# A change to a kernel

A Trainium2 kernel in Tile for eight cores. Each change is traced through the code before it is run; then its result is given, and at the end why.

## The inputs

From the reference program:

~~~python
kernel_name = 'mk_seq_postln_d1_jaxref_r4_3b8f8a'
~~~

The reference program's inputs, by name, type and shape, before any split over the cores:

~~~text
L0_attn_hidden_states: bfloat16 [8, 512, 512]
L0_attn_in_proj_w: bfloat16 [2048, 512]
L0_attn_conv_w: bfloat16 [1024, 4]
L0_attn_conv_b: bfloat16 [1024]
L0_attn_x_proj_w: bfloat16 [64, 1024]
L0_attn_dt_proj_w: bfloat16 [1024, 32]
L0_attn_dt_proj_b: bfloat16 [1024]
L0_attn_A_log: bfloat16 [1024, 16]
L0_attn_D: bfloat16 [1024]
L0_attn_out_proj_w: bfloat16 [512, 1024]
L0_ffn_gate_w: bfloat16 [8, 512]
L0_ffn_expert_w: bfloat16 [8, 512, 512]
L0_ffn_expert_b: bfloat16 [8, 512]
~~~

## The kernel

This version passes the check below. Parts that the changes do not touch are left out, as marked.

~~~python
from concourse import mybir
import concourse.bass as bass
F32 = mybir.dt.float32
BF = mybir.dt.bfloat16
FH = mybir.dt.float16
AF = mybir.ActivationFunctionType
ALU = mybir.AluOpType
AX = ("core_a", "core_b", "hbm")
T = 128
NCH = 4
M = 8
NS = 16
NG = NCH * M * 4
NPE = 8
def input_shard_spec():
    return {
        "L0_attn_hidden_states": (AX, None, None),
        "L0_ffn_expert_w": (AX, None, None),
        "L0_attn_out_proj_w": (None, AX),
    }
def kernel(tc, ins, outs):
    nc = tc.nc
    PS = bass.MemoryType.PSUM
    g = {k.split("_", 2)[2] if k.startswith("L0_attn") or k.startswith("L0_ffn") else k: v for k, v in ins.items()}
    hid, w_in, conv_w, conv_b = g["hidden_states"], g["in_proj_w"], g["conv_w"], g["conv_b"]
    w_x, w_dt, b_dt, A_log, D_, w_o = g["x_proj_w"], g["dt_proj_w"], g["dt_proj_b"], g["A_log"], g["D"], g["out_proj_w"]
    gate_w, ew, eb = g["gate_w"], g["expert_w"], g["expert_b"]
    out = outs[0]
    groups = [list(range(8))]
    from contextlib import ExitStack
    with ExitStack() as st:
        pool = lambda name, bufs, **k: st.enter_context(tc.tile_pool(name=name, bufs=bufs, **k))
        cst = pool("cst", 1)
        stg = pool("stg", 2)
        wk = pool("wk", 2)
        wk1 = pool("wk1", 1)
        wk3 = pool("wk3", 3)
        dr = pool("dr", 2, space=bass.MemoryType.DRAM)
        pA = pool("pA", 1, space=PS)
        pB = pool("pB", 2, space=PS)
        pY = pool("pY", 1, space=PS)
        pM = pool("pM", 4, space=PS)
        st.enter_context(tc.manual_schedule(engines=None))
        x_sb = cst.tile([128, NCH, 512], BF, name="x_sb")
        ident = cst.tile([128, 128], BF, name="ident")
        identh = cst.tile([128, 128], FH, name="identh")
        ones = cst.tile([128, T], BF, name="ones")
        cw16 = cst.tile([128, M, 5], BF, name="cw16")
        cw = cst.tile([128, M, 5], F32, name="cw")
        smallw = wk3.tile([128, 2048], BF, name="h")
        xpn = smallw[:, 0:1024]
        dtn = smallw[:, 1024:2048].rearrange("p (m k) -> p m k", m=M)
        al = cst.tile([128, M, NS], BF, name="al")
        A32 = cst.tile([128, M, NS], F32, name="A32")
        D16 = cst.tile([128, M], BF, name="D16")
        gwn = wk3.tile([128, 512], BF, name="te")
        ebp = cst.tile([128, 512], BF, name="ebp")
        bias1 = cst.tile([128, 1], F32, name="bias1")
        g16 = cst.tile([128, 128], BF, name="g16")
        wT = cst.tile([128, 4, 2048], BF, name="wT")
        wall = cst.tile([128, 8, 5, 512], BF, name="wall")
        Dw = cst.tile([128, M, 5, 128], BF, name="Dw")
        DA = cst.tile([128, M, NPE, 128], BF, name="DA")
        DD = cst.tile([128, M, 128], BF, name="DD")
        xpT = cst.tile([128, M, 128], BF, name="xpT")
        dtT = cst.tile([128, 1024], BF, name="dtT")
        gwT = cst.tile([128, 4, 128], BF, name="gwT")
        hl = cst.tile([128, M, NS], BF, name="hl")
        NDA = 8
        dAb = [cst.tile([128, 4, T], F32, name=f"dA{i}") for i in range(NDA)]
        py4 = pY.tile([128, 4, T], F32, name="py4")
        wxs = stg.tile([128, 8, 512], BF, name="stg")
        wzs = stg.tile([128, 8, 512], BF, name="stg")
        nc.sync.dma_start(out=x_sb[:, 0, :], in_=hid[0, 0:128, :])
        def ld_wx(i):
            nc.sync.dma_start(out=wxs[:, 2 * i:2 * i + 2, :], in_=w_in[256 * i:256 * i + 256, :].rearrange("(m p) k -> p m k", p=128))
# ... lines 77 to 103 left out
        def pmt(dt=F32, shape=(4, 128)):
            if wide[0]:
                alt[0] = (alt[0] + 1) % 7
                p, nm = [(pM, "pm"), (pB, "pb"), (pM, "pm"), (pA, "pa"), (pM, "pm"), (pB, "pb"), (pM, "pm")][alt[0]]
                return p.tile([128, *shape], dt, name=nm)
            return pM.tile([128, *shape], dt, name="pm")
        wide = [True]
        def acopy(d, s):
            nc.scalar.copy(d, s)
        def vcopy(d, s):
            nc.vector.tensor_copy(d, s)
        def transpose4(dst, srcs, ev, dt=BF):
            p = pmt(dt)
            for j, s in enumerate(srcs):
                nc.tensor.transpose(p[:, j, :], s, (ident if dt == BF else identh)[:])
            ev(dst, p[:])
        def load_exp_ln(sid=6):
            nc.scalar.add_instruction(mybir.InstLoadActFuncSet(name=nc.get_next_instruction_name(), act_func_set_id=sid, engine=mybir.EngineType.Activation))
        def prep_w(half, m, ev):
            src = wzs if half else wxs
            mm = half * 8 + m
            transpose4(wT[:, :, mm * 128:(mm + 1) * 128], [src[:, m, kt * 128:(kt + 1) * 128] for kt in range(4)], ev)
        def prep_Dw(hf):
            for m, k in [(m, k) for m in range(hf * 4, hf * 4 + 4) for k in range(4)] + [(m, 4) for m in range(hf * 4, hf * 4 + 4)]:
                if True:
                    nc.vector.tensor_scalar(out=Dw[:, m, k, :], in0=ident[:], scalar1=cw[:, m, k:k + 1], scalar2=None, op0=ALU.mult)
        def prep_Dw_p(hf):
            sl = slice(hf * 4, hf * 4 + 4)
            nc.gpsimd.tensor_tensor(out=Dw[:, sl], in0=ident[:].unsqueeze(1).unsqueeze(1).to_broadcast([128, 4, 5, 128]),
                                    in1=cw16[:, sl].unsqueeze(3).to_broadcast([128, 4, 5, 128]), op=ALU.mult)
        def prep_xpT(hf, ev):
            transpose4(xpT[:, hf * 4:hf * 4 + 4, :], [xpn[:, (hf * 4 + j) * 128:(hf * 4 + j + 1) * 128] for j in range(4)], ev)
        def prep_dtT(hf, ev):
            transpose4(dtT[:, hf * 512:(hf + 1) * 512].rearrange("p (j d) -> p j d", j=4), [dtn[:, hf * 4 + j, :] for j in range(4)], ev)
        def prep_DA_v(m):
            for i in range(NPE):
                n = i + 4 * (i // 4)
                nc.vector.tensor_scalar(out=DA[:, m, i, :], in0=ident[:], scalar1=A32[:, m, n:n + 1], scalar2=None, op0=ALU.mult)
        def prep_DA_p(m):
            for i in range(2):
                nc.gpsimd.tensor_tensor(out=DA[:, m, 4 * i:4 * i + 4, :], in0=ident[:].unsqueeze(1).to_broadcast([128, 4, 128]),
                                        in1=A32[:, m, 8 * i:8 * i + 4].unsqueeze(2).to_broadcast([128, 4, 128]), op=ALU.mult)
        def prep_DD():
            nc.gpsimd.tensor_tensor(out=DD[:], in0=ident[:].unsqueeze(1).to_broadcast([128, M, 128]),
                                    in1=D16[:].unsqueeze(2).to_broadcast([128, M, 128]), op=ALU.mult)
        own = {}
        def own_load():
            own["n"] = stg.tile([128, 8, 512], BF, name="stg")
            nc.sync.dma_start(out=own["n"][:, 0:4, :], in_=ew[0].rearrange("(a p) k -> p a k", p=128))
            nc.sync.dma_start(out=own["n"][:, 4, :].rearrange("p (a k) -> p a k", a=4), in_=w_o[:, :].rearrange("(a p) k -> p a k", p=128))
            nc.sync.dma_start(out=ebp[0:8, :], in_=eb[:, :])
            own["t"] = stg.tile([128, 8, 512], BF, name="stg")
        def own_T(i):
            n, t = own["n"], own["t"]
            if i < 4:
                srcs = [n[:, a, i * 128:(i + 1) * 128] for a in range(4)]
            else:
                srcs = [n[:, 4, a * 128:(a + 1) * 128] for a in range(4)]
            transpose4(t[:, i, :].rearrange("p (a o) -> p a o", a=4), srcs, vcopy)
        def own_send():
            with tc.collective(replica_groups=groups, shared_outs=[wall[:]], sems=1) as cc:
                (recv,) = cc.sems
                inc = cc.remote_dma_broadcast_einops(wall[:], own["t"][:, 0:5, :], remote_sem=recv, repeat="R p a f -> S p R a f")
                cc.wait_inc(recv, inc, acquire=[wall[:]])
        def prep_gate():
            transpose4(gwT[:], [gwn[:, kt * 128:(kt + 1) * 128] for kt in range(4)], acopy)
        S = [dict() for _ in range(NCH)]
        def pro_xT(c):
            s = S[c]
            s["xT"] = wk.tile([128, 4, T], BF, name="xT")
            transpose4(s["xT"][:], [x_sb[:, c, kt * 128:(kt + 1) * 128] for kt in range(4)], acopy)
            s["xin"] = wk.tile([128, M, 3 + T], FH, name="xin")
            if c == 0:
                nc.gpsimd.memset(s["xin"][:, :, 0:3], 0.0)
            else:
                nc.gpsimd.tensor_copy(s["xin"][:, :, 0:3], S[c - 1]["xin"][:, :, T:T + 3])
        def mm_w(c, p, j, m):
            for kt in range(4):
                nc.tensor.matmul(p[:, j, :], wT[:, kt, m * 128:(m + 1) * 128], S[c]["xT"][:, kt, :], start=(kt == 0), stop=(kt == 3))
        def pro_in(c, i, ev=acopy):
            s = S[c]
            if i % 2 == 0:
                s["pin"] = pmt()
            p = s["pin"]
            for j in (2 * (i % 2), 2 * (i % 2) + 1):
                mm_w(c, p, j, (i // 2) * 4 + j)
            if i % 2:
                hf = i // 2
                ev(s["xin"][:, hf * 4:hf * 4 + 4, 3:3 + T], p[:])
        def pro_conv(c, i):
            s = S[c]
            if i % 2 == 0:
                s["pc", i // 2] = pmt()
            p = s["pc", i // 2]
            for j in (2 * (i % 2), 2 * (i % 2) + 1):
                m = (i // 2) * 4 + j
                for k in range(4):
                    nc.tensor.matmul(p[:, j, :], Dw[:, m, k, :], s["xin"][:, m, k:k + T], start=(k == 0), stop=False)
                nc.tensor.matmul(p[:, j, :], Dw[:, m, 4, :], ones[:], start=False, stop=True)
        def pro_z(c, i):
            s = S[c]
            if i % 2 == 0:
                s["pz", i // 2] = pmt()
            for j in (2 * (i % 2), 2 * (i % 2) + 1):
                mm_w(c, s["pz", i // 2], j, 8 + (i // 2) * 4 + j)
            if i == 0:
                s["sz"] = wk.tile([128, M, T], FH, name="sz")
            if i % 2:
                hf = i // 2
                acopy(s["sz"][:, hf * 4:hf * 4 + 4, :], s["pz", hf][:])
        def silu_x(c, hf):
            s = S[c]
            if hf == 0:
                s["xc"] = wk.tile([128, M, T], FH, name="xc")
            nc.scalar.activation(s["xc"][:, hf * 4:hf * 4 + 4, :], s["pc", hf][:], AF.Silu)
        def silu_z(c):
            sz = S[c]["sz"]
            nc.scalar.activation(sz[:], sz[:], AF.Silu)
        def pro_silu(c):
            silu_x(c, 0)
            silu_x(c, 1)
            silu_z(c)
            load_exp_ln()
        def pro_xp(c):
            s = S[c]
            xc = s["xc"]
            p = pmt(F32, (512,))
            for m in range(M):
                nc.tensor.matmul(p[:, 0:T], xpT[:, m, :], xc[:, m, :], start=(m == 0), stop=(m == M - 1))
            for m in range(M):
                nc.tensor.matmul(p[:, T:T + NS], xc[:, m, :], xpT[:, m, 96:112], start=(m == 0), stop=(m == M - 1))
            s["dtC"] = wk.tile([128, T], BF, name="dtC")
            s["BT"] = wk.tile([128, NS], F32, name="BT")
            if c == 0:
                nc.vector.tensor_scalar(out=s["dtC"][:], in0=p[:, 0:T], scalar1=bias1[:], scalar2=None, op0=ALU.add)
                nc.vector.tensor_copy(s["BT"][:], p[:, T:T + NS])
            else:
                nc.scalar.activation(s["dtC"][:], p[:, 0:T], AF.Identity, bias=bias1[:])
                nc.scalar.copy(s["BT"][:], p[:, T:T + NS])
            cd = dr.tile([NS, T], BF, name="cd")
            nc.sync.dma_start(out=cd[:], in_=s["dtC"][64:80, :])
            s["Cb"] = wk.tile([128, NS, T], BF, name="Cb")
            nc.sync.dma_start(out=s["Cb"][:], in_=cd[:].partition_broadcast(128))
        def pro_Bd(c, q):
            s = S[c]
            if q == 0:
                s["Bd"] = wk.tile([128, NS, T], BF, name="Bd")
            if c == 0:
                for n in range(4 * q, 4 * q + 4):
                    nc.vector.tensor_scalar(out=s["Bd"][:, n, :], in0=ident[:], scalar1=s["BT"][:, n:n + 1], scalar2=None, op0=ALU.mult)
            else:
                nc.gpsimd.tensor_tensor(out=s["Bd"][:, 4 * q:4 * q + 4, :], in0=ident[:].unsqueeze(1).to_broadcast([128, 4, 128]),
                                        in1=s["BT"][:, 4 * q:4 * q + 4].unsqueeze(2).to_broadcast([128, 4, 128]), op=ALU.mult)
        def pro_dt(c, hf):
            s = S[c]
            if hf == 0:
                s["dl"] = wk.tile([128, M, T], BF, name="dl")
            p = pmt()
            for j in range(4):
                m = hf * 4 + j
                nc.tensor.matmul(p[:, j, :], dtT[:, m * 128:(m + 1) * 128], s["dtC"][:], start=True, stop=True)
            a = wk.tile([128, 4, T], F32, name="spa")
            nc.scalar.activation(a[:], p[:], AF.Abs)
            nc.scalar.activation(a[:], a[:], AF.Exp, scale=-1.0)
            nc.scalar.activation(a[:], a[:], AF.Ln, bias=1.0)
            s["spp", hf] = (p, a)
        def pro_sp(c, hf):
            s = S[c]
            p, a = s["spp", hf]
            sl = slice(hf * 4, hf * 4 + 4)
            nc.vector.scalar_tensor_tensor(out=s["dl"][:, sl, :], in0=p[:], scalar=0.0, in1=a[:], op0=ALU.max, op1=ALU.add)
            u = wk.tile([128, 4, T], BF, name="u")
            nc.vector.tensor_tensor(out=u[:], in0=s["dl"][:, sl, :], in1=s["xc"][:, sl, :], op=ALU.mult)
            s["u", hf] = u
        def pro_u(c, hf):
            s = S[c]
            if hf == 0:
                s["uT"] = wk.tile([128, 1024], BF, name="uT")
            transpose4(s["uT"][:, hf * 512:(hf + 1) * 512].rearrange("p (j d) -> p j d", j=4), [s["u", hf][:, j, :] for j in range(4)], acopy)
        def pro_da0(c):
            s = S[c]
            e = wk1.tile([128, M, NS], F32, name="e0")
            nc.gpsimd.tensor_tensor(out=e[:], in0=A32[:], in1=s["dl"][:, :, 0:1].to_broadcast([128, M, NS]), op=ALU.mult)
            s["da0"] = wk1.tile([128, M, NS], F32, name="da0")
            nc.scalar.activation(s["da0"][:], e[:], AF.Exp)
        gt = {}
        def on_pe(G):
            return G % 2 == 0
        def g_pa(G):
            c, m, q = G // 32, (G // 4) % 8, G % 4
            s = S[c]
            pa = pA.tile([128, 4, T], F32, name="pa")
            for j in range(4):
                nc.tensor.matmul(pa[:, j, :], DA[:, m, 2 * q + j, :], s["dl"][:, m, :], start=True, stop=True)
            s["pa", m, q] = pa
        def g_exp(G):
            c, m, q = G // 32, (G // 4) % 8, G % 4
            dA = dAb[G % NDA]
            if on_pe(G):
                nc.scalar.activation(dA[:, :, 1:], S[c]["pa", m, q][:, :, 1:], AF.Exp)
            else:
                for j in range(4):
                    n = 4 * q + j
                    nc.scalar.activation(dA[:, j, 1:], S[c]["dl"][:, m, 1:], AF.Exp, scale=A32[:, m, n:n + 1])
        def g_pb(G):
            c, m, q = G // 32, (G // 4) % 8, G % 4
            s = S[c]
            pb = pB.tile([128, 4, T], F32, name="pb")
            nc.tensor.matmul(pb[:].rearrange("p a t -> p (a t)"), s["uT"][:, m * 128:(m + 1) * 128],
                             s["Bd"][:, 4 * q:4 * q + 4, :].rearrange("p a t -> p (a t)"), start=True, stop=(c == 0))
            if c > 0:
                nc.tensor.matmul(pb[:, :, 0], ident[:], gt[c, m][:, 4 * q:4 * q + 4], start=False, stop=True)
            s["pb", m, q] = pb
        def g_gt(c, m):
            if 0 < c < NCH:
                gt[c, m] = wk3.tile([128, NS], BF, name="gt")
                nc.gpsimd.tensor_tensor(out=gt[c, m][:], in0=S[c]["da0"][:, m, :], in1=hl[:, m, :], op=ALU.mult)
        def g_scan(G):
            c, m, q = G // 32, (G // 4) % 8, G % 4
            s = S[c]
            if q == 0:
                s["h", m] = wk3.tile([128, NS, T], BF, name="h")
            nc.vector.tensor_tensor_scan(s["h", m][:, 4 * q:4 * q + 4, :].rearrange("p a t -> p (a t)"),
                                         dAb[G % NDA][:].rearrange("p a t -> p (a t)"), s["pb", m, q][:].rearrange("p a t -> p (a t)"),
                                         0.0, ALU.mult, ALU.add)
        def g_prod(G):
            c, m, q = G // 32, (G // 4) % 8, G % 4
            s = S[c]
            h = s["h", m]
            pr = wk3.tile([128, 8, T], BF, name="pr")
            k = 4 * (q - 1)
            eng = nc.vector if G == NG - 1 else nc.gpsimd
            eng.tensor_tensor(out=pr[:], in0=h[:, k:k + 8, :], in1=s["Cb"][:, k:k + 8, :], op=ALU.mult)
            s["pr", m, q] = pr
            if q == 3 and c + 1 < NCH:
                nc.gpsimd.tensor_copy(hl[:, m, :], h[:, :, T - 1])
        def g_py(G, half):
            c, m, q = G // 32, (G // 4) % 8, G % 4
            s = S[c]
            py = py4[:, m % 4, :]
            if q == 1 and half == 0:
                nc.tensor.matmul(py, DD[:, m, :], s["xc"][:, m, :], start=True, stop=False)
            for j in range(4 * half, 4 * half + 4):
                nc.tensor.matmul(py, ident[:], s["pr", m, q][:, j, :], start=False, stop=(q == 3 and j == 7))
        def g_gate(c, m):
            s = S[c]
            if m == 0:
                s["yg"] = wk.tile([128, M, T], BF, name="yg")
            nc.vector.tensor_tensor(out=s["yg"][:, m, :], in0=py4[:, m % 4, :], in1=s["sz"][:, m, :], op=ALU.mult)
        def ln_stats(src, eps=1e-5):
            st6 = wk1.tile([128, 6], F32, name="st6")
            mv = wk1.tile([128, 2], F32, name="mv")
            rs = wk.tile([128, 2], F32, name="rs")
            ve = wk.tile([128, 2], F32, name="ve")
# ... lines 358 to 365 left out
        def ln_apply(dst, src, rs):
            nc.scalar.activation(dst, src, AF.Identity, bias=rs[:, 1:2], scale=rs[:, 0:1])
        def epi_out(c, i):
            s = S[c]
            if i == 0:
                s["po"] = pmt(F32, (512,))
                nc.tensor.matmul(s["po"][:], ident[:], x_sb[:, c, :], start=True, stop=False)
            for m in ((0, 1), (2, 3, 4), (5, 6, 7))[i]:
                nc.tensor.matmul(s["po"][:], s["yg"][:, m, :], wall[:, m, 4, :], start=False, stop=(m == M - 1))
        def epi_ln1(c):
            s = S[c]
            s["rs1"] = ln_stats(s["po"][:])
            s["x1"] = wk1.tile([128, 512], FH, name="x1")
            ln_apply(s["x1"][:], s["po"][:], s["rs1"])
        def epi_x1T(c):
            s = S[c]
            s["x1T"] = wk1.tile([128, 4, T], FH, name="x1T")
            transpose4(s["x1T"][:], [s["x1"][:, kt * 128:(kt + 1) * 128] for kt in range(4)], acopy, FH)
        def epi_gate1(c):
            s = S[c]
            p = pmt(F32, (512,))
            for kt in range(4):
                nc.tensor.matmul(p[:, 0:8], s["x1T"][:, kt, :], gwT[:, kt, 0:8], start=(kt == 0), stop=(kt == 3))
            s["plg"] = p
        def epi_gate1b(c):
            s = S[c]
            p = s["plg"]
            lg = wk1.tile([128, 8], F32, name="lg")
            nc.vector.tensor_copy(lg[:], p[:, 0:8])
            t8 = wk1.tile([128, 8], F32, name="t8")
            nc.vector.max(t8[:], lg[:])
            nm = wk1.tile([128, 1], F32, name="nm")
            nc.vector.tensor_scalar(out=nm[:], in0=t8[:, 0:1], scalar1=-1.0, scalar2=None, op0=ALU.mult)
            e8 = wk1.tile([128, 8], F32, name="e8")
            nc.scalar.activation(e8[:], lg[:], AF.Exp, bias=nm[:])
            s["gate"] = (lg, t8, e8)
        def epi_gate2(c):
            s = S[c]
            lg, t8, e8 = s["gate"]
            ge = wk.tile([128, 8], F32, name="ge")
            sm = wk1.tile([128, 1], F32, name="sm")
            nc.vector.scalar_tensor_tensor(out=ge[:], in0=lg[:], scalar=t8[:, 1:2], in1=e8[:], op0=ALU.is_ge, op1=ALU.mult, accum_out=sm[:])
            nc.vector.reciprocal(sm[:], sm[:])
            nc.vector.tensor_scalar(out=ge[:], in0=ge[:], scalar1=sm[:], scalar2=None, op0=ALU.mult)
            s["ge"] = ge
            nc.vector.tensor_copy(g16[:, 0:8], ge[:])
        def epi_gate3(c):
            s = S[c]
            pt = pmt(BF)
            nc.tensor.transpose(pt[:, 0, :], g16[:], ident[:])
            s["gT"] = wk1.tile([128, 128], BF, name="gT")
            nc.scalar.copy(s["gT"][:], pt[:, 0, :])
        def epi_moe_mm(c, e):
            s = S[c]
            p = pmt(F32, (512,))
            for kt in range(4):
                nc.tensor.matmul(p[:], s["x1T"][:, kt, :], wall[:, e, kt, :], start=(kt == 0), stop=(kt == 3))
            s["pe", e] = p
        def epi_moe_ev(c, e):
            s = S[c]
            if e in DVE_E:
                if e == 1:
                    s["acc"] = wk1.tile([128, 512], FH, name="acc")
                nc.vector.scalar_tensor_tensor(out=s["acc"][:], in0=s["pe", e][:], scalar=s["ge"][:, e:e + 1],
                                               in1=(s["x1"] if e == 1 else s["acc"])[:], op0=ALU.mult, op1=ALU.add)
            else:
                te = wk3.tile([128, 512], BF, name="te")
                nc.scalar.activation(te[:], s["pe", e][:], AF.Copy, scale=s["ge"][:, e:e + 1])
                s["te", e] = te
        def epi_moe_pf(c, alone=False):
            s = S[c]
            s["pf"] = pmt(F32, (512,))
            nc.tensor.matmul(s["pf"][:], s["gT"][:], ebp[:], start=True, stop=alone)
        def epi_moe_acc(c, e):
            s = S[c]
            if e == 7:
                nc.tensor.matmul(s["pf"][:], identh[:], s["acc"][:], start=False, stop=True)
            elif e not in DVE_E:
                nc.tensor.matmul(s["pf"][:], ident[:], s["te", e][:], start=False, stop=False)
        def epi_fin(c):
            s = S[c]
            rs = ln_stats(s["pf"][:])
            s["res"] = wk1.tile([128, 512], BF, name="res")
            ln_apply(s["res"][:], s["pf"][:], rs)
        def epi_send(c):
            s = S[c]
            ev = stg.tile([128, 8, 512], BF, name="stg")
            with tc.collective(replica_groups=groups, shared_outs=[ev[:]], sems=1) as cc:
                (recv,) = cc.sems
                inc = cc.remote_dma_broadcast_einops(ev[:], s["res"][:], remote_sem=recv, repeat="R p f -> S p R f")
                cc.wait_inc(recv, inc, acquire=[ev[:]])
            s["ev"] = ev
        def epi_store(c):
            nc.sync.dma_start(out=out[:, c * 128:(c + 1) * 128, :].rearrange("r p f -> p r f"), in_=S[c]["ev"][:])
        def U(cost, gap, f, *a, act=0.0, ps=0, need=0):
            def run():
                f(*a)
            run.nm = getattr(f, '__name__', '') + str(a)
            run.act, run.ps, run.need = act, ps, max(need, ps)
            return (cost, gap, run)
        EPACE = [0.0, 13000.0, 13000.0]
        def two(i):
            return dict(ps=1 if i % 2 == 0 else -1, act=0.43 if i % 2 else 0.0)
        def pro_phase1(c):
            L = [U(264, 0, pro_xT, c, act=0.43, need=1)]
            L += [U(528, 2 if i == 0 else 0, pro_in, c, i, **two(i)) for i in range(4)]
            L += [U(528, 0, pro_z, c, i, **two(i)) for i in range(4)]
            L += [U(660, 0, pro_conv, c, i, ps=1 - i % 2) for i in range(4)]
            return L
        def pro_phase2(c):
            A = [U(1100, 2, pro_xp, c, act=0.3, need=1), U(264, 2, pro_dt, c, 0, act=1.4, ps=1), U(264, 0, pro_dt, c, 1, act=1.4, ps=1),
                 U(0, 3, pro_sp, c, 0, ps=-1), U(0, 0, pro_sp, c, 1, ps=-1), U(0, 0, pro_da0, c, act=0.2)]
            B = [U(0, 0, pro_Bd, c, 0), U(264, 1, pro_u, c, 0, act=0.43, need=1), U(0, 0, pro_Bd, c, 1), U(264, 0, pro_u, c, 1, act=0.43, need=1),
                 U(0, 0, pro_Bd, c, 2), U(0, 0, pro_Bd, c, 3)]
            return A, B
        def weave(A, B):
            out_ = []
            na, nb = len(A), len(B)
            ib = 0
            for ia, a in enumerate(A):
                out_.append(a)
                while ib * na < (ia + 1) * nb and ib < nb:
                    out_.append(B[ib])
                    ib += 1
            return out_ + B[ib:]
        def epi_units(c):
            def ev(e):
                return U(0, 1, epi_moe_ev, c, e, act=0.0 if e in DVE_E else 0.52, ps=-1)
            def mm(e):
                return U(1060, 0, epi_moe_mm, c, e, ps=1)
            L = [U(800, 0, epi_out, c, 0, ps=1), U(800, 0, epi_out, c, 1), U(800, 0, epi_out, c, 2), U(0, 1, epi_ln1, c, act=0.95, ps=-1),
                 U(264, 3, epi_x1T, c, act=0.43, need=1), U(100, 2, epi_gate1, c, ps=1), mm(0),
                 U(0, 2, epi_gate1b, c, act=0.2, ps=-1), mm(1), U(0, 1, epi_gate2, c), U(60, 1, epi_gate3, c, act=0.15, need=1), U(264, 1, epi_moe_pf, c, ps=1)]
            for e in range(8):
                L.append(ev(e))
                if e + 2 < 8:
                    L.append(mm(e + 2))
                if e > 0 and (e - 1) not in DVE_E:
                    L.append(U(264, 0, epi_moe_acc, c, e - 1))
            L += [U(264, 1, epi_moe_acc, c, 7), U(0, 1, epi_fin, c, act=0.95, ps=-1), U(0, 2, epi_send, c), U(0, 5, epi_store, c)]
            return L
        def pro_list(c):
            L = []
            P1 = pro_phase1(c + 1) if c + 1 < NCH else []
            if c == 0:
                pw = [U(264, 0, prep_w, 1, m, vcopy, need=1) for m in range(8)]
                L += [U(264, 0, pro_dt, 0, 1, act=1.4, ps=1), P1.pop(0)] + pw[0:3] + [U(0, 1, pro_sp, 0, 1, ps=-1), U(264, 1, pro_u, 0, 1, act=0.43, need=1)]
                L += pw[3:]
                L += [U(528, 1 if i == 0 else 0, pro_z, 0, i, **two(i)) for i in range(4)] + P1[0:4]
                P1 = P1[4:]
                L.append(U(0, "hole3", lambda: [silu_z(0), load_exp_ln(), S[0].update(zdone=True)]))
                L.append(U(0, 0, own_load))
            if c + 1 == NCH:
                return L
            A, B = pro_phase2(c + 1)
            if c > 0:
                P1 = P1[:5] + [U(0, "s8", lambda: None)] + P1[5:]
            L += P1 + [U(0, "hole4", pro_silu, c + 1, ps=-2)]
            L += A + (B if c > 0 else weave(B, [U(264, 0, own_T, i, need=1) for i in range(5)] + [U(264, 0, prep_gate, act=0.43, need=1)] + [U(0, 0, own_send)]))
            return L
        DVE_E = (1, 4, 7)
        ASC = 0.72
        DBG = True
# ... lines 529 to 531 left out
        for m in range(4):
            prep_w(0, m, acopy if m != 3 else vcopy)
            if m == 0:
                for mm, k in [(mm, k) for mm in range(4) for k in range(4)]:
                    nc.vector.tensor_scalar(out=Dw[:, mm, k, :], in0=ident[:], scalar1=cw[:, mm, k:k + 1], scalar2=None, op0=ALU.mult)
        prep_Dw_p(1)
        pro_in(0, 0)
        for m in range(4, 6):
            prep_w(0, m, vcopy if m == 4 else acopy)
        pro_in(0, 1)
        nc.vector.tensor_copy(cw[:, :, 4:5], cw16[:, :, 4:5])
        for mm in range(4):
            nc.vector.tensor_scalar(out=Dw[:, mm, 4, :], in0=ident[:], scalar1=cw[:, mm, 4:5], scalar2=None, op0=ALU.mult)
        nc.scalar.activation(A32[:], al[:], AF.Exp)
        load_exp_ln(18)
        for m in range(6, 8):
            prep_w(0, m, vcopy)
        nc.vector.tensor_scalar(out=A32[:], in0=A32[:], scalar1=-1.0, scalar2=None, op0=ALU.mult)
        for m in range(2, 4):
            prep_DA_p(m)
        prep_DD()
        pro_in(0, 2)
        pro_conv(0, 0)
        pro_in(0, 3, vcopy)
        pro_conv(0, 1)
        silu_x(0, 0)
        prep_xpT(0, vcopy)
        prep_xpT(1, vcopy)
        pro_conv(0, 2)
        pro_conv(0, 3)
        silu_x(0, 1)
        load_exp_ln()
        prep_dtT(0, vcopy)
        prep_dtT(1, vcopy)
        prep_DA_v(0)
        pro_xp(0)
        pro_dt(0, 0)
        for q in range(4):
            pro_Bd(0, q)
        pro_sp(0, 0)
# ... lines 572 to 576 left out
        nc.gpsimd.tensor_copy(identh[:], ident[:])
        wide[0] = False
        LE = NDA - 2
        npa = 0
        exp_done = {-1: 0.0, -2: 0.0}
        act_free = 0.0
        for n in range(2):
            g_exp(n)
            exp_done[n] = 0.0
            npa += 1
        g_pb(0)
        PYL = 4
        GDL = 2
        pq, eq, gates = [], [], []
        psum = [0]
        state = {"p": [0.0, 0.0, 9, 0.0], "e": [0.0, 0.0, 9, 0.0]}
        def pop(q, key, limit, here, k, force):
            nonlocal act_free
            stt = state[key]
            used = 0.0
            while q:
                cost, gap, f = q[0]
                hole = 0
                if gap == "s8":
                    if k < 6:
                        break
                elif isinstance(gap, str):
                    hole = int(gap[4:])
                    if npa - G < 5 and not force:
                        break
                elif not force:
                    if stt[2] < min(gap, 1) or (gap and G < stt[3] - 0.3):
                        break
                    if f.act >= 0.9 and npa - G < 4:
                        break
                if psum[0] + f.need > 4:
                    break
                if cost and not force and (stt[0] + cost / 2 > limit or (here + used and here + used + cost > 1500)):
                    break
                q.pop(0)
                f()
                if DBG:
                    print('DBG', key, G // 32, k, npa - G, round(act_free - G, 2), f.nm, psum[0])
                act_free = max(act_free, G) + ASC * (hole + f.act)
                psum[0] += f.ps
                stt[0] += cost
                used += cost
                stt[2] = 0
                if hole or f.act:
                    stt[3] = act_free
                elif gap:
                    stt[3] = 0.0
            return used
        for G in range(NG + PYL + 3 + GDL):
            k = G % 32
            c = G // 32
            if k == 0 and G < NG:
                assert not pq, len(pq)
                pq = pro_list(c)
                state["p"] = [0.0, sum(u[0] for u in pq), 9, 0.0]
            if k == 6 and 0 < c < NCH:
                eq += epi_units(c - 1)
                state["e"][1] += sum(u[0] for u in epi_units(c - 1))
            P = G - PYL - 2 - GDL
            if P >= 0 and P % 4 == 3:
                gates.append((P // 32, (P // 4) % 8))
            while gates and (gates[0][0] > 0 or S[0].get("zdone")):
                g_gate(*gates.pop(0))
            if G + 1 < NG:
                g_pb(G + 1)
            emitted = 0
            while npa < NG and npa <= G + LE and emitted < 2:
                if on_pe(npa):
                    if exp_done.get(npa - 2, 0.0) > G + 0.5 and npa > G + 1:
                        break
                    g_pa(npa)
                g_exp(npa)
                act_free = max(act_free, G) + ASC * (0.45 if on_pe(npa) else 1.1)
                exp_done[npa] = act_free
                npa += 1
                emitted += 1
            if G < NG:
                g_scan(G)
                if G % 4 == 3 and G + 5 < NG and G >= 27:
                    g_gt((G + 5) // 32, ((G + 5) // 4) % 8)
                if G % 2 == 1:
                    g_prod(G)
            for half in range(2):
                P = G - PYL - half
                if P >= 0 and P % 2 == 1 and P < NG:
                    g_py(P, half)
            if G >= NG:
                for key in state:
                    state[key][2] += 1
                pop(eq, "e", 1e9, 0.0, 31, False)
                continue
            for key in state:
                state[key][2] += 1
            PEND = 20.0
            here = pop(pq, "p", state["p"][1] * (k + 1) / PEND, 0.0, k, k >= 28)
            if eq:
                if c < NCH - 1:
                    lim = EPACE[c] * (k - 5) / 26.0 + sum(EPACE[1:c])
                else:
                    lim = sum(EPACE) + (state["e"][1] - sum(EPACE)) * (k + 1) / 26.0
                pop(eq, "e", lim, here, k, False)
            if k == 31:
                print("DBG", c, len(eq), state["e"])
        c = NCH - 1
        def filler(n):
            while eq and n > 0:
                u = eq.pop(0)
                u[2]()
                n -= max(u[0], 1)
        for i in range(3):
            epi_out(c, i)
        epi_ln1(c)
        filler(4000)
        epi_x1T(c)
        filler(1000)
        wide[0] = True
        epi_gate1(c)
        epi_gate1b(c)
        filler(1e9)
        for e in range(3):
            epi_moe_mm(c, e)
        epi_gate2(c)
        epi_gate3(c)
        epi_moe_pf(c, True)
        s = S[c]
        acc = wk.tile([128, 512], F32, name="spa")
        nc.vector.tensor_tensor(out=acc[:], in0=s["pf"][:], in1=s["x1"][:], op=ALU.add)
        for e in range(8):
            if e + 3 < 8:
# ... lines 711 to 717 left out
~~~

## The check

Each version is built for the chip and then run in the instruction-level simulator with its race detector on. The run must end, and the outputs must be finite and agree with the reference within bounds. A version can fail by a data race, a semaphore race, a deadlock, NaN or inf, wrong values, a read of memory that it has not written, or a refusal by the build. The simulator fills memory that was never written with NaN and refuses most reads of bytes that still belong to an earlier tile. Tile gives a tile its slot at its first write; tiles of one tag take their slots in the order in which the code first writes them, while other ready work may be reordered; a deadlock over slots is found when the kernel is built. The race detector takes semaphore waits and drains, with what follows from them, as order. Queue order serves between TensorE's matmuls and transposes, except in the row-tile case below; on another engine it does not order a compute instruction's write after an earlier compute instruction's read, whatever the distance. It also counts as data races, when nothing orders them, two engines on one PSUM bank and 32-partition quadrant, reads included; two matmuls from different row tiles of one tiling mode into one bank and quadrant; and two Pool instructions in which different Q7 cores both read or both write the same 16 partitions, the cores being counted from each operand's start partition. A wait on an engine's compute instruction covers its earlier compute instructions. Most reads of SBUF or PSUM bytes last written under another tensor's name are refused, padding included.

## Change 1, to the kernel above

~~~diff
--- before.py
+++ after.py
@@ -27,6 +27,7 @@
     gate_w, ew, eb = g["gate_w"], g["expert_w"], g["expert_b"]
     out = outs[0]
     groups = [list(range(8))]
+    NPM = 4
     from contextlib import ExitStack
     with ExitStack() as st:
         pool = lambda name, bufs, **k: st.enter_context(tc.tile_pool(name=name, bufs=bufs, **k))
@@ -37,9 +38,9 @@
         wk3 = pool("wk3", 3)
         dr = pool("dr", 2, space=bass.MemoryType.DRAM)
         pA = pool("pA", 1, space=PS)
-        pB = pool("pB", 2, space=PS)
+        pB = pool("pB", 7 - 1 - NPM, space=PS)
         pY = pool("pY", 1, space=PS)
-        pM = pool("pM", 4, space=PS)
+        pM = pool("pM", NPM, space=PS)
         st.enter_context(tc.manual_schedule(engines=None))
         x_sb = cst.tile([128, NCH, 512], BF, name="x_sb")
         ident = cst.tile([128, 128], BF, name="ident")
@@ -182,34 +183,30 @@
                 nc.tensor.matmul(p[:, j, :], wT[:, kt, m * 128:(m + 1) * 128], S[c]["xT"][:, kt, :], start=(kt == 0), stop=(kt == 3))
         def pro_in(c, i, ev=acopy):
             s = S[c]
-            if i % 2 == 0:
+            hf, j = i // 4, i % 4
+            if j == 0:
                 s["pin"] = pmt()
-            p = s["pin"]
-            for j in (2 * (i % 2), 2 * (i % 2) + 1):
-                mm_w(c, p, j, (i // 2) * 4 + j)
-            if i % 2:
-                hf = i // 2
-                ev(s["xin"][:, hf * 4:hf * 4 + 4, 3:3 + T], p[:])
-        def pro_conv(c, i):
-            s = S[c]
-            if i % 2 == 0:
-                s["pc", i // 2] = pmt()
-            p = s["pc", i // 2]
-            for j in (2 * (i % 2), 2 * (i % 2) + 1):
-                m = (i // 2) * 4 + j
-                for k in range(4):
-                    nc.tensor.matmul(p[:, j, :], Dw[:, m, k, :], s["xin"][:, m, k:k + T], start=(k == 0), stop=False)
-                nc.tensor.matmul(p[:, j, :], Dw[:, m, 4, :], ones[:], start=False, stop=True)
+            mm_w(c, s["pin"], j, i)
+            if j == 3:
+                ev(s["xin"][:, hf * 4:hf * 4 + 4, 3:3 + T], s["pin"][:])
+        def pro_conv(c, m):
+            s = S[c]
+            hf, j = m // 4, m % 4
+            if j == 0:
+                s["pc", hf] = pmt()
+            p = s["pc", hf]
+            for k in range(4):
+                nc.tensor.matmul(p[:, j, :], Dw[:, m, k, :], s["xin"][:, m, k:k + T], start=(k == 0), stop=False)
+            nc.tensor.matmul(p[:, j, :], Dw[:, m, 4, :], ones[:], start=False, stop=True)
         def pro_z(c, i):
             s = S[c]
-            if i % 2 == 0:
-                s["pz", i // 2] = pmt()
-            for j in (2 * (i % 2), 2 * (i % 2) + 1):
-                mm_w(c, s["pz", i // 2], j, 8 + (i // 2) * 4 + j)
+            hf, j = i // 4, i % 4
+            if j == 0:
+                s["pz", hf] = pmt()
+            mm_w(c, s["pz", hf], j, 8 + i)
             if i == 0:
                 s["sz"] = wk.tile([128, M, T], FH, name="sz")
-            if i % 2:
-                hf = i // 2
+            if j == 3:
                 acopy(s["sz"][:, hf * 4:hf * 4 + 4, :], s["pz", hf][:])
         def silu_x(c, hf):
             s = S[c]
@@ -228,8 +225,12 @@
             s = S[c]
             xc = s["xc"]
             p = pmt(F32, (512,))
+            s["pxp"] = p
             for m in range(M):
                 nc.tensor.matmul(p[:, 0:T], xpT[:, m, :], xc[:, m, :], start=(m == 0), stop=(m == M - 1))
+        def pro_xp2(c):
+            s = S[c]
+            xc, p = s["xc"], s["pxp"]
             for m in range(M):
                 nc.tensor.matmul(p[:, T:T + NS], xc[:, m, :], xpT[:, m, 96:112], start=(m == 0), stop=(m == M - 1))
             s["dtC"] = wk.tile([128, T], BF, name="dtC")
@@ -415,12 +416,12 @@
             nc.tensor.transpose(pt[:, 0, :], g16[:], ident[:])
             s["gT"] = wk1.tile([128, 128], BF, name="gT")
             nc.scalar.copy(s["gT"][:], pt[:, 0, :])
-        def epi_moe_mm(c, e):
-            s = S[c]
-            p = pmt(F32, (512,))
-            for kt in range(4):
-                nc.tensor.matmul(p[:], s["x1T"][:, kt, :], wall[:, e, kt, :], start=(kt == 0), stop=(kt == 3))
-            s["pe", e] = p
+        def epi_moe_mm(c, e, half=None):
+            s = S[c]
+            if half != 1:
+                s["pe", e] = pmt(F32, (512,))
+            for kt in (range(4) if half is None else range(2 * half, 2 * half + 2)):
+                nc.tensor.matmul(s["pe", e][:], s["x1T"][:, kt, :], wall[:, e, kt, :], start=(kt == 0), stop=(kt == 3))
         def epi_moe_ev(c, e):
             s = S[c]
             if e in DVE_E:
@@ -463,17 +464,16 @@
             run.nm = getattr(f, '__name__', '') + str(a)
             run.act, run.ps, run.need = act, ps, max(need, ps)
             return (cost, gap, run)
-        EPACE = [0.0, 13000.0, 13000.0]
-        def two(i):
-            return dict(ps=1 if i % 2 == 0 else -1, act=0.43 if i % 2 else 0.0)
+        def four(i, act=0.43):
+            return dict(ps={0: 1, 3: -1}.get(i % 4, 0), act=act if i % 4 == 3 else 0.0)
         def pro_phase1(c):
             L = [U(264, 0, pro_xT, c, act=0.43, need=1)]
-            L += [U(528, 2 if i == 0 else 0, pro_in, c, i, **two(i)) for i in range(4)]
-            L += [U(528, 0, pro_z, c, i, **two(i)) for i in range(4)]
-            L += [U(660, 0, pro_conv, c, i, ps=1 - i % 2) for i in range(4)]
+            L += [U(264, 2 if i == 0 else 0, pro_in, c, i, **four(i)) for i in range(8)]
+            L += [U(264, 0, pro_z, c, i, **four(i)) for i in range(8)]
+            L += [U(330, 0, pro_conv, c, i, ps=int(i % 4 == 0)) for i in range(8)]
             return L
         def pro_phase2(c):
-            A = [U(1100, 2, pro_xp, c, act=0.3, need=1), U(264, 2, pro_dt, c, 0, act=1.4, ps=1), U(264, 0, pro_dt, c, 1, act=1.4, ps=1),
+            A = [U(528, 2, pro_xp, c, ps=1), U(528, 0, pro_xp2, c, act=0.3, ps=-1), U(264, 2, pro_dt, c, 0, act=1.4, ps=1), U(264, 0, pro_dt, c, 1, act=1.4, ps=1),
                  U(0, 3, pro_sp, c, 0, ps=-1), U(0, 0, pro_sp, c, 1, ps=-1), U(0, 0, pro_da0, c, act=0.2)]
             B = [U(0, 0, pro_Bd, c, 0), U(264, 1, pro_u, c, 0, act=0.43, need=1), U(0, 0, pro_Bd, c, 1), U(264, 0, pro_u, c, 1, act=0.43, need=1),
                  U(0, 0, pro_Bd, c, 2), U(0, 0, pro_Bd, c, 3)]
@@ -492,14 +492,14 @@
             def ev(e):
                 return U(0, 1, epi_moe_ev, c, e, act=0.0 if e in DVE_E else 0.52, ps=-1)
             def mm(e):
-                return U(1060, 0, epi_moe_mm, c, e, ps=1)
+                return [U(530, 0, epi_moe_mm, c, e, 0, ps=1), U(530, 0, epi_moe_mm, c, e, 1)]
             L = [U(800, 0, epi_out, c, 0, ps=1), U(800, 0, epi_out, c, 1), U(800, 0, epi_out, c, 2), U(0, 1, epi_ln1, c, act=0.95, ps=-1),
-                 U(264, 3, epi_x1T, c, act=0.43, need=1), U(100, 2, epi_gate1, c, ps=1), mm(0),
-                 U(0, 2, epi_gate1b, c, act=0.2, ps=-1), mm(1), U(0, 1, epi_gate2, c), U(60, 1, epi_gate3, c, act=0.15, need=1), U(264, 1, epi_moe_pf, c, ps=1)]
+                 U(264, 3, epi_x1T, c, act=0.43, need=1), U(100, 2, epi_gate1, c, ps=1), *mm(0),
+                 U(0, 2, epi_gate1b, c, act=0.2, ps=-1), *mm(1), U(0, 1, epi_gate2, c), U(60, 1, epi_gate3, c, act=0.15, need=1), U(264, 1, epi_moe_pf, c, ps=1)]
             for e in range(8):
                 L.append(ev(e))
                 if e + 2 < 8:
-                    L.append(mm(e + 2))
+                    L += mm(e + 2)
                 if e > 0 and (e - 1) not in DVE_E:
                     L.append(U(264, 0, epi_moe_acc, c, e - 1))
             L += [U(264, 1, epi_moe_acc, c, 7), U(0, 1, epi_fin, c, act=0.95, ps=-1), U(0, 2, epi_send, c), U(0, 5, epi_store, c)]
@@ -511,15 +511,15 @@
                 pw = [U(264, 0, prep_w, 1, m, vcopy, need=1) for m in range(8)]
                 L += [U(264, 0, pro_dt, 0, 1, act=1.4, ps=1), P1.pop(0)] + pw[0:3] + [U(0, 1, pro_sp, 0, 1, ps=-1), U(264, 1, pro_u, 0, 1, act=0.43, need=1)]
                 L += pw[3:]
-                L += [U(528, 1 if i == 0 else 0, pro_z, 0, i, **two(i)) for i in range(4)] + P1[0:4]
-                P1 = P1[4:]
+                L += [U(264, 1 if i == 0 else 0, pro_z, 0, i, **four(i)) for i in range(8)] + P1[0:8]
+                P1 = P1[8:]
                 L.append(U(0, "hole3", lambda: [silu_z(0), load_exp_ln(), S[0].update(zdone=True)]))
                 L.append(U(0, 0, own_load))
             if c + 1 == NCH:
                 return L
             A, B = pro_phase2(c + 1)
             if c > 0:
-                P1 = P1[:5] + [U(0, "s8", lambda: None)] + P1[5:]
+                P1 = P1[:9] + [U(0, "s8", lambda: None)] + P1[9:]
             L += P1 + [U(0, "hole4", pro_silu, c + 1, ps=-2)]
             L += A + (B if c > 0 else weave(B, [U(264, 0, own_T, i, need=1) for i in range(5)] + [U(264, 0, prep_gate, act=0.43, need=1)] + [U(0, 0, own_send)]))
             return L
@@ -535,10 +535,12 @@
                 for mm, k in [(mm, k) for mm in range(4) for k in range(4)]:
                     nc.vector.tensor_scalar(out=Dw[:, mm, k, :], in0=ident[:], scalar1=cw[:, mm, k:k + 1], scalar2=None, op0=ALU.mult)
         prep_Dw_p(1)
-        pro_in(0, 0)
+        for i in range(2):
+            pro_in(0, i)
         for m in range(4, 6):
             prep_w(0, m, vcopy if m == 4 else acopy)
-        pro_in(0, 1)
+        for i in range(2, 4):
+            pro_in(0, i)
         nc.vector.tensor_copy(cw[:, :, 4:5], cw16[:, :, 4:5])
         for mm in range(4):
             nc.vector.tensor_scalar(out=Dw[:, mm, 4, :], in0=ident[:], scalar1=cw[:, mm, 4:5], scalar2=None, op0=ALU.mult)
@@ -550,21 +552,26 @@
         for m in range(2, 4):
             prep_DA_p(m)
         prep_DD()
-        pro_in(0, 2)
-        pro_conv(0, 0)
-        pro_in(0, 3, vcopy)
-        pro_conv(0, 1)
+        for i in range(4, 6):
+            pro_in(0, i)
+        for i in range(2):
+            pro_conv(0, i)
+        for i in range(6, 8):
+            pro_in(0, i, vcopy)
+        for i in range(2, 4):
+            pro_conv(0, i)
         silu_x(0, 0)
         prep_xpT(0, vcopy)
         prep_xpT(1, vcopy)
-        pro_conv(0, 2)
-        pro_conv(0, 3)
+        for i in range(4, 8):
+            pro_conv(0, i)
         silu_x(0, 1)
         load_exp_ln()
         prep_dtT(0, vcopy)
         prep_dtT(1, vcopy)
         prep_DA_v(0)
         pro_xp(0)
+        pro_xp2(0)
         pro_dt(0, 0)
         for q in range(4):
             pro_Bd(0, q)
@@ -577,6 +584,9 @@
         nc.gpsimd.tensor_copy(identh[:], ident[:])
         wide[0] = False
         LE = NDA - 2
+        PEND = 20.0
+        CMAX = 1000.0
+        BUD = [620.0, 720.0, 720.0, 620.0]
         npa = 0
         exp_done = {-1: 0.0, -2: 0.0}
         act_free = 0.0
@@ -589,54 +599,54 @@
         GDL = 2
         pq, eq, gates = [], [], []
         psum = [0]
-        state = {"p": [0.0, 0.0, 9, 0.0], "e": [0.0, 0.0, 9, 0.0]}
-        def pop(q, key, limit, here, k, force):
+        rel = []
+        stt = {"p": [9, 0.0], "e": [9, 0.0]}
+        done = {"p": 0.0, "e": 0.0}
+        def ready(q, key, k, force):
+            cost, gap, f = q[0]
+            if psum[0] + f.need + sum(t > G for t in rel) > NPM:
+                return False
+            if gap == "s8":
+                return k >= 6
+            if isinstance(gap, str):
+                return force or npa - G >= 5
+            if force:
+                return True
+            if stt[key][0] < min(gap, 1) or (gap and G < stt[key][1] - 0.3):
+                return False
+            return f.act < 0.9 or npa - G >= 4
+        def emit(q, key, k):
             nonlocal act_free
-            stt = state[key]
-            used = 0.0
-            while q:
-                cost, gap, f = q[0]
-                hole = 0
-                if gap == "s8":
-                    if k < 6:
-                        break
-                elif isinstance(gap, str):
-                    hole = int(gap[4:])
-                    if npa - G < 5 and not force:
-                        break
-                elif not force:
-                    if stt[2] < min(gap, 1) or (gap and G < stt[3] - 0.3):
-                        break
-                    if f.act >= 0.9 and npa - G < 4:
-                        break
-                if psum[0] + f.need > 4:
-                    break
-                if cost and not force and (stt[0] + cost / 2 > limit or (here + used and here + used + cost > 1500)):
-                    break
-                q.pop(0)
-                f()
-                if DBG:
-                    print('DBG', key, G // 32, k, npa - G, round(act_free - G, 2), f.nm, psum[0])
-                act_free = max(act_free, G) + ASC * (hole + f.act)
-                psum[0] += f.ps
-                stt[0] += cost
-                used += cost
-                stt[2] = 0
-                if hole or f.act:
-                    stt[3] = act_free
-                elif gap:
-                    stt[3] = 0.0
-            return used
+            cost, gap, f = q.pop(0)
+            f()
+            hole = int(gap[4:]) if isinstance(gap, str) and gap[0] == "h" else 0
+            if DBG:
+                print('DBG', key, G // 32, k, npa - G, round(act_free - G, 2), f.nm, psum[0], round(credit, 0))
+            act_free = max(act_free, G) + ASC * (hole + f.act)
+            psum[0] += f.ps
+            rel[:] = [t for t in rel if t > G]
+            if f.act or hole:
+                for _ in range(max(-f.ps, 1 if f.need > f.ps == 0 else 0)):
+                    rel.append(act_free)
+            done[key] += cost
+            stt[key][0] = 0
+            if hole or f.act:
+                stt[key][1] = act_free
+            elif gap:
+                stt[key][1] = 0.0
+            return cost
+        credit = 0.0
         for G in range(NG + PYL + 3 + GDL):
             k = G % 32
             c = G // 32
             if k == 0 and G < NG:
                 assert not pq, len(pq)
                 pq = pro_list(c)
-                state["p"] = [0.0, sum(u[0] for u in pq), 9, 0.0]
+                stt["p"] = [9, 0.0]
+                done["p"] = 0.0
+                ptotal = sum(u[0] for u in pq)
             if k == 6 and 0 < c < NCH:
                 eq += epi_units(c - 1)
-                state["e"][1] += sum(u[0] for u in epi_units(c - 1))
             P = G - PYL - 2 - GDL
             if P >= 0 and P % 4 == 3:
                 gates.append((P // 32, (P // 4) % 8))
@@ -645,7 +655,7 @@
             if G + 1 < NG:
                 g_pb(G + 1)
             emitted = 0
-            while npa < NG and npa <= G + LE and emitted < 2:
+            while npa < NG and npa <= G + LE and emitted < 2 and (npa < 32 or "da0" in S[npa // 32]):
                 if on_pe(npa):
                     if exp_done.get(npa - 2, 0.0) > G + 0.5 and npa > G + 1:
                         break
@@ -665,23 +675,27 @@
                 P = G - PYL - half
                 if P >= 0 and P % 2 == 1 and P < NG:
                     g_py(P, half)
+            for key in stt:
+                stt[key][0] += 1
             if G >= NG:
-                for key in state:
-                    state[key][2] += 1
-                pop(eq, "e", 1e9, 0.0, 31, False)
                 continue
-            for key in state:
-                state[key][2] += 1
-            PEND = 20.0
-            here = pop(pq, "p", state["p"][1] * (k + 1) / PEND, 0.0, k, k >= 28)
-            if eq:
-                if c < NCH - 1:
-                    lim = EPACE[c] * (k - 5) / 26.0 + sum(EPACE[1:c])
-                else:
-                    lim = sum(EPACE) + (state["e"][1] - sum(EPACE)) * (k + 1) / 26.0
-                pop(eq, "e", lim, here, k, False)
+            credit = min(credit + BUD[c], CMAX)
+            force = k >= 26
+            while pq or eq:
+                pline = ptotal * min((k + 1) / PEND, 1.0)
+                first = "p" if pq and (done["p"] < pline or not eq) else "e"
+                pick = None
+                for key in (first, "e" if first == "p" else "p"):
+                    q = pq if key == "p" else eq
+                    fo = force and key == "p"
+                    if q and ready(q, key, k, fo) and (fo or q[0][0] == 0 or credit >= q[0][0] / 2):
+                        pick = key
+                        break
+                if pick is None:
+                    break
+                credit -= emit(pq if pick == "p" else eq, pick, k)
             if k == 31:
-                print("DBG", c, len(eq), state["e"])
+                print("DBG", c, len(eq), credit)
         c = NCH - 1
         def filler(n):
             while eq and n > 0:
~~~

### Trace

1. The hunks in order, without judgement.
 - `NPM = 4`; pB becomes `7 - 1 - NPM`, pM becomes NPM.
 - `pro_in`, `pro_z` and `pro_conv` go from four units each to eight, one `j` slice per unit, on tag "pm".
 - `pro_xp` keeps its PSUM tile in `s["pxp"]`; the new `pro_xp2` writes columns T:T+NS and evacuates.
 - `epi_moe_mm` gains `half`.
 - `two` becomes `four`, with new costs and `ps`; the unit lists and P1 indices follow.
 - The prologue calls are split likewise.
 - `pop` is replaced by `ready`/`emit`, with `rel`, `credit` and `BUD`.
 - Exps of a later chunk wait for `"da0" in S[npa // 32]`.
 - Force starts at k=26; the tail iterations no longer pop `eq`.

2. PSUM space: pA 1 + pB 2 + pY 1 + pM 4 = 8 banks. The Trainium skill's PSUM page gives 8 banks, so it fits exactly and no pool changed size.

3. Does a split accumulation group lose its has_written bits? The PSUM page says a first matmul clears the bits of the whole bank over the written quadrants, not the data. In `pro_in`, each `mm_w` runs kt 0..3 inside one unit, so each `j` group is closed before the next opens in that bank. `pro_conv` runs its five matmuls for one `m` in one unit. `pro_xp` closes columns 0:T at m=7 before `pro_xp2` starts T:T+NS; the data of 0:T stay. `epi_moe_mm` half 0 does kt 0,1 with start at 0, half 1 does kt 2,3 with stop at 3. Between the halves other units write only other live tiles, hence other banks. Nothing clears those bits midway.

4. Indices. Prologue: `pro_in(0,0)` and `pro_in(0,1)` follow `prep_w` 0..3; `pro_in(0,4..5)` follow `prep_w(0,4..5)`, and 6 and 7 come later. Evacuation happens at i=3 and i=7, into `xin` halves 0 and 1. `pro_conv(0,0)` follows the evacuation of half 0, and `pro_conv(0,4)` that of half 1. Tile calls keep the old order, so `wide` rotation is unaltered. For c=0, `P1.pop(0)` is `pro_xT`, `P1[0:8]` the eight `pro_in`. `P1[:9]` for c>0 is xT plus eight. These agree.

5. Can pM be over-subscribed, giving a slot cycle? Counts: in/z +1 at i%4==0 and -1 at 3; conv +1 at 0 and 4, with `pro_silu` -2; xp +1, xp2 -1; dt +1 each, sp -1 each; mm half 0 +1, ev -1. `ready` refuses when `psum[0] + f.need + sum(t > G for t in rel) > NPM`. An acquire ends at most at 4, and a release moves at most as many into `rel`, so the sum stays ≤4 and a releasing unit with need 0 is never refused.

6. Can both queues hold and wait? p waits holding one (conv half 0 or dt 0) and needs one. e can hold pe, pe and pf, but then its next units, up to and including an `ev`, have need 0. With e at 2 and p at 1, one bank is free; if p takes it, `pro_silu` or `pro_sp` needs none. `rel` entries expire as G grows. No closed wait.

7. py4 overwrite: `g_gate` for chunk 0 waits for zdone, while `g_py` of m=4 restarts `py4[:, 0]` at P=17, G=21. Does the slower `BUD` of 620 push zdone too late? By hand: G=0 emits dt and xT (credit 92); G=1 three `prep_w`; G=3 `pro_sp`; G=4 `pro_u` and three `prep_w`; G=5 two more. `pro_z` 0..7 take G=6..9, `pro_in` 0..3 G=10, 4..5 G=11, 6..7 G=12. npa-G is 7, so hole3 passes at G=12. That is well before 21.

8. Chunk 0, later part: z and conv of chunk 1 cost 2112+2640=4752; from 128 credit plus 620 a step they end near G=20. `pro_silu` then sets act_free near 24, xp near 24, and dt waits about two more. `g_gt` at G=27 reads `S[1]["da0"]`. At k=26 force drops gaps and credit; no e units exist, psum is 0, and `rel` holds about one entry. dt 0 and 1, sp and da0 all pass at G=26. The B units follow in the same step or the next, before `g_pb(32)` at G=31.

9. The npa guard: could scan G lack its exp? At G=26 npa may rest at 32, which is still ahead of G+1. At k=0 the assertion on `pq` means da0 exists, and two exps per step precede `g_scan`; the other break needs npa > G+1. Closed. The ring `dAb` stays bounded by `npa <= G + LE`, LE=6 under 8.

10. Chunks 1 and 2 share pM with e. p's total is 9240 and pline is 462 a step against 720, so silu falls near k=15 or 16 and dt near k=22. e's three epi_out units cost 2400, so e holds one bank then, two or three later. Could da0 miss k=26? It could, for one, if both dt units are still queued at force and e holds two banks with an unexpired `rel`; dt 1 would then be refused and `S[c + 1]["da0"]` would be missing at k=27. p is picked first while behind pline, which makes this unlikely. It cannot be excluded by hand, since act_free decides it.

11. Is `yg` m=7 written before `epi_out(c, 2)`? Its gate comes at P=32c+31, G=P+8, k=7 of the next chunk, before the queue pops. At k=6 credit is at most 1000: one epi_out leaves 200, below the 400 that `credit >= q[0][0] / 2` asks. The third unit cannot go at k=6.

12. End: leftovers of chunk 2 run through `filler`. `epi_ln1(3)` takes the single `x1` slot, so, to be safe, `ev(1)` of chunk 2 must already be out; for the same safety `epi_x1T(3)` needs its last `mm` out. From k=6 of chunk 3, credit is about 26·620=16120 against 13152 of e. The gap chain is about 25 steps, and `ev(1)` sits in its first half; `filler(4000)` covers three more mm. Holding ≤3 banks plus `po` makes 4. It closes with some margin.

13. Names: `emit` reads `credit`, assigned before the first call; `state`, `two` and `EPACE` have no printed use left. The left-out 711 to 717 are not judged; `half=None` preserves the old call.

14. Forecast: no certain fault was found. The riskiest access is `g_gt`'s read of `S[c]["da0"]`, closed for chunk 1 by `force = k >= 26`, and for the later chunks only likely safe, by p's priority and pline. The residual risk is a Python key error or failed assertion while building. A pass is expected.

Verdict before the run: it passes the check (chance of passing: 76 in 100).

### Result

The version deadlocked.

~~~text
concourse.bass_interp.DeadlockException: Deadlock detected!
Tile x1_3474 (needed by I-3475, InstActivation from kernel.py::368) is waiting for a slot of tag 'x1' (without tag= or offset=, a tile's tag is its name) of pool 'wk1' (bufs=1); all of that tag's slots are held by x1_3458.
If the tiles on a line above must be live at the same time, raise bufs= for their tag or give some of them another tag.
Core 0, ins I-3478, InstMatmult from kernel.py::119 deadlocked waiting for instruction I-3475, InstActivation from kernel.py::368 to complete in instruction I-3478
Core 0, ins I-3479, InstMatmult from kernel.py::119 deadlocked waiting for instruction I-3475, InstActivation from kernel.py::368 to complete in instruction I-3479
Core 0, ins I-3479, InstMatmult from kernel.py::119 deadlocked waiting for instruction I-3478, InstMatmult from kernel.py::119 to start in instruction I-3479
Core 0, ins I-3480, InstMatmult from kernel.py::119 deadlocked waiting for instruction I-3479, InstMatmult from kernel.py::119 to start in instruction I-3480
Core 0, ins I-3481, InstMatmult from kernel.py::119 deadlocked waiting for instruction I-3478, InstMatmu
~~~

## Trying a fix

`x1` has one slot in `wk1`. `x1_3458` is the tail's `epi_ln1(3)`; only a few numbers later, `x1_3474` with write I-3475 is `epi_ln1(2)`, popped from `eq` by `filler(4000)`. I-3478 to I-3480, at `transpose4`, are then chunk 2's `epi_x1T`; the message is cut after them. Chunk 3's `x1` is freed only by readers written later, `epi_x1T(3)` first, and these queue behind the blocked transposes. The change's `ready`/`emit` pacing, gaps plus `rel`, left chunk 2 before `epi_ln1` at loop end; its bare `continue` also dropped the late pops. Step 12 named the slot but counted credit. One repair is to emit chunk 2's last `x1` and `x1T` readers before chunk 3's writes. Draining before the tail does so whatever the pacing leaves.

~~~diff
--- before.py
+++ after.py
@@ -703,14 +703,12 @@
                 u[2]()
                 n -= max(u[0], 1)
+        filler(1e9)
         for i in range(3):
             epi_out(c, i)
         epi_ln1(c)
-        filler(4000)
         epi_x1T(c)
-        filler(1000)
         wide[0] = True
         epi_gate1(c)
         epi_gate1b(c)
-        filler(1e9)
         for e in range(3):
             epi_moe_mm(c, e)
~~~

All units of chunk 2 now precede `epi_out(3, 0)`, so every single-slot tile of `wk1` passes from chunk 2 to chunk 3 in order. Drained alone, the list holds at most three `pm` tiles, under NPM of 4; the drain runs with `wide` false. The main loop is unchanged, and the message showed no stall in it. Remaining risk is a race or wrong value the deadlock hid, or the left-out tail relying on the old interleaving. Chance of passing: 86 in 100.

The patched version passed the check.

The pass confirms that draining `eq` before `epi_out(3, 0)` is enough for the check; it does not show which pacing condition made the backlog, and the patched version was not run on a chip. It cures the fault but gives up the tail's interleaving of old units with chunk 3's steps. Restoring the dropped late pops alone could not release `epi_ln1`: `npa - G` is at most 0 there. A partial drain before `epi_ln1(c)` is another place.

## Why change 1 failed

The check's rule decides: tiles of one tag get their slot in the order in which the code first writes them, and `x1` has a single slot. The tail's order, `epi_ln1(c)` before `filler(4000)`, already stood in the first kernel, which passes. Its pacing must therefore have let chunk 2's `epi_ln1` out before the tail, and the readers of its tile far enough that none of them waited for work queued behind `epi_ln1(3)`. No line guarded that order.

On a chip. The build stops while the instructions are being ordered, so no program exists and nothing reaches a chip.

The trace in hindsight. Step 12 went wrong. It stated a condition that would be enough, "`ev(1)` of chunk 2 must already be out", then closed it with about "26·620=16120 against 13152 of e". That sum assumes no backlog from chunk 1 and no credit lost at `CMAX`. From chunk 1 on, credit is 65920 and the work 57936 (39456 epilogue, 18480 prologue), so about eleven capped idle steps at 720 use up the margin for a full drain. For the head to stand still at chunk 2's `epi_ln1`, about 18700 of credit must go unused, so the budget alone does not settle it and the conditions in `ready` count too.

It also skipped `f.act < 0.9 or npa - G >= 4`, which can hold `epi_ln1`. The chain has 19 units with a gap, each needing a step of its own, and the waits on `act_free` come on top, so "about 25 steps" was an estimate and not a bound. "`filler(4000)` covers three more mm" missed that the filler starts at the queue's head, after chunk 3 owns `x1`. The printed order `epi_ln1(c)`, `filler(4000)` shows the trap; the exact backlog needs the schedule run by hand.

Step 10's missing `da0` did not occur: the build reached the tail. Step 14 ranked that read above the single `x1` slot. The patched version leaves the pacing as it was and passes, since the drain makes the order independent of the backlog.

To carry over. When a change replaces the pacing of a work queue whose leftovers are drained after a later chunk has taken a one-slot tile, trace where the queue's head stands at loop end, with carried backlog, capped credit and the conditions that hold each unit. A total of budget against cost does not show that the earlier holder's readers are out.
